# A change to a kernel

A Trainium2 kernel in raw Bass. Each change is traced through the code before it is run; then its result is given, and at the end why.

## The inputs

The reference program's inputs, by name, type and shape:

~~~text
x: float32 [4, 256, 128]
ctx_1024: float32 [4, 256, 128]
g_xattn: float32 [1]
g_ffn: float32 [1]
L0_ffn_router_w: float32 [8, 128]
L0_ffn_actor_w1: float32 [50, 128]
L0_ffn_actor_b1: float32 [50]
L0_ffn_actor_w2: float32 [6, 50]
L0_ffn_actor_b2: float32 [6]
L0_ffn_gate_w: float32 [8, 336, 128]
L0_ffn_up_w: float32 [8, 336, 128]
L0_ffn_down_w: float32 [8, 128, 336]
~~~

## The kernel

This version passes the check below. Parts that the changes do not touch are left out, as marked.

~~~python
from contextlib import ExitStack
import concourse.bass as bass
from concourse import mybir
BATCH, ROWS, DIM = 4, 256, 128
EXPERTS, INNER, MAX_K, ACTOR = 8, 336, 6, 50
P = 128
TILES = BATCH * ROWS // P
HALVES = ROWS // P
LANE_COLS = 16
LANES = ROWS // LANE_COLS
QUAD = 32
LAG = 2
GROUP = 8
RING = 4 * GROUP
STEPS = 288
GROUPS = STEPS // GROUP
TURNS = STEPS // RING
BLOCK = 8
BLOCKS = ROWS // BLOCK
CHUNK_ENDS = [96, 192, 240, 256]
SKEW = LAG * (LANES - 1)
D_WIDTH = ROWS + 2 * SKEW + 4
M_PAD = 32
M_WIDTH = STEPS + M_PAD + 8
SUB = 112
SUBS = INNER // SUB
HALF_TOKENS = BATCH * P
FAR = 1e30
LABEL = 1.0 / 1024
ACTOR_PAD = 64
UNITS = HALVES * EXPERTS
V_TOTAL = UNITS * SUBS
V_SCORES = 4
def v_wide(u):
    return max(SUBS * u + 3, V_SCORES + 1)
def v_scale(u):
    return SUBS * u + 6
def v_turn(h):
    return v_scale((h + 1) * EXPERTS - 1) + (2 if h < HALVES - 1 else 0)
def adds(u):
    return u - u // EXPERTS
C_IDENT, C_DIAG, C_BATCH, C_EARLIER, C_ORDER, C_FIRST, C_MINE, C_PICK = 0, 128, 160, 288, 352, 360, 361, 365
C_WIDTH = 373
H_IDENT, H_LABEL, H_TWICE, H_TWICE2, H_TWICE4 = 0, 128, 384, 640, 896
H_WIDTH = 1152
def build(nc, x_tok, ctx_t, ctx_blk, gates, w_gate, w_up, w_down, w_router, w_a1, b_a1, w_a2, b_a2,
          const32, const16, dist_dram, mask_dram, out):
    F32, F16, F32R = mybir.dt.float32, mybir.dt.float16, mybir.dt.float32r
    ALU, ACT, AX = mybir.AluOpType, mybir.ActivationFunctionType, mybir.AxisListType
    with ExitStack() as stack:
        def sb(name, shape, dtype=F32):
            return stack.enter_context(nc.sbuf_tensor(name, shape, dtype))
        def sem(name):
            return stack.enter_context(nc.semaphore(name))
        x = sb("x", [P, TILES, DIM])
        c32 = sb("c32", [P, C_WIDTH])
        c16 = sb("c16", [P, H_WIDTH], F16)
# ... lines 58 to 67 left out
        bb = sb("bb", [P, TILES])
        entry = sb("entry", [BATCH, BLOCKS])
        gu_hi = sb("gu_hi", [P, EXPERTS, 2, INNER], F32R)
        dn_hi = sb("dn_hi", [SUB, EXPERTS, SUBS * DIM], F32R)
        with nc.sbuf_tensor("gu_w", [P, EXPERTS, 2, INNER], F32) as gu_w, \
                nc.sbuf_tensor("dn_w", [SUB, EXPERTS, SUBS * DIM], F32) as dn_w:
# ... lines 74 to 82 left out
        def sb(name, shape, dtype=F32):
            return alignment.enter_context(nc.sbuf_tensor(name, shape, dtype))
        KT = sb("KT", [P, HALVES, 2, BATCH, ROWS], F16)
# ... lines 86 to 90 left out
        def sb(name, shape, dtype=F32):
            return early.enter_context(nc.sbuf_tensor(name, shape, dtype))
        ctxT = sb("ctxT", [P, BATCH * ROWS])
        ctxsq = sb("ctxsq", [P, BATCH * ROWS])
        ctxsum = sb("ctxsum", [P, BATCH * ROWS])
        sq_junk = sb("sq_junk", [P, DIM])
        xnT = sb("xnT", [P, TILES * P])
        DT = sb("DT", [P, TILES, D_WIDTH])
        Dk = sb("Dk", [P, LANE_COLS, STEPS])
# ... lines 100 to 103 left out
        K = sb("K", [P, LANE_COLS, 2, STEPS + 2], F16)
        early.close()
        def sb(name, shape, dtype=F32):
            return alignment.enter_context(nc.sbuf_tensor(name, shape, dtype))
        notleft = sb("notleft", [P, BLOCK, ROWS], F16)
        up = sb("up", [P, BLOCK, ROWS], F16)
        exit2 = sb("exit2", [P, BLOCK, ROWS], F16)
        upsum = sb("upsum", [P, BLOCK, ROWS], F16)
        lab = sb("lab", [P, 2, ROWS + 1], F16)
        lab_t = sb("lab_t", [P, ROWS], F16)
        lab_e = sb("lab_e", [P, ROWS], F16)
        block_map = sb("block_map", [BATCH, BLOCKS, ROWS], F16)
        junk = sb("junk", [P, ROWS])
        entry0 = sb("entry0", [P, 1])
        junk32 = sb("junk32", [P, BLOCKS])
        within = sb("within", [P, BLOCK, ROWS], F16)
        q = sb("q", [P, BLOCK])
        path = sb("path", [P, BLOCK, ROWS], F32R)
        alignment.close()
        def sb(name, shape, dtype=F32):
            return stack.enter_context(nc.sbuf_tensor(name, shape, dtype))
# ... lines 125 to 149 left out
        bank = [stack.enter_context(nc.psum_tensor(f"bank{i}", [P, 512], F32)) for i in range(8)]
        x_in, ctx_in, c32_in, c16_in, ctxb_in = map(sem, ("x_in", "ctx_in", "c32_in", "c16_in", "ctxb_in"))
        gates_in, weights_in, router_in = map(sem, ("gates_in", "weights_in", "router_in"))
        cleared = sem("cleared")
        ring_clear = sem("ring_clear")
        dve_step = sem("dve_step")
        var_ready, std_ready, xn_ready = map(sem, ("var_ready", "std_ready", "xn_ready"))
        bb_ready, xnT_psum, xnT_ready, ctxsq_ready = map(sem, ("bb_ready", "xnT_psum", "xnT_ready", "ctxsq_ready"))
        ctxsum_psum, ctxsum_ready, act_step = map(sem, ("ctxsum_psum", "ctxsum_ready", "act_step"))
        warm_clear = sem("warm_clear")
        warm = sem("warm")
        gate_psum, gate_ready = map(sem, ("gate_psum", "gate_ready"))
        dot_psum, sqdist_ready, dist_ready = map(sem, ("dot_psum", "sqdist_ready", "dist_ready"))
        dist_stored = [sem(f"dist_stored_{h}") for h in range(HALVES)]
        lanes_in = [sem(f"lanes_in_{h}") for h in range(HALVES)]
        masks_stored = sem("masks_stored")
        dring_ready = sem("dring_ready")
        sweep = sem("sweep")
        diff_ready = sem("diff_ready")
        signs_ready = sem("signs_ready")
        masks_moved = sem("masks_moved")
        w_hi_ready, w_lo_ready = sem("w_hi_ready"), sem("w_lo_ready")
        masks_psum, notleft_ready, up_ready, exit_ready = map(sem, ("masks_psum", "notleft_ready", "up_ready", "exit_ready"))
        up_label_ready, upsum_ready = sem("up_label_ready"), sem("upsum_ready")
        labels_ready, map_moved, entries_ready = map(sem, ("labels_ready", "map_moved", "entries_ready"))
        entry_psum, path_ready, attn_psum, x1_ready = map(sem, ("entry_psum", "path_ready", "attn_psum", "x1_ready"))
        var2_ready, std2_ready, xn2_ready = map(sem, ("var2_ready", "std2_ready", "xn2_ready"))
        xT_psum, xT_ready, xT_hi_ready, xT_lo_ready = map(sem, ("xT_psum", "xT_ready", "xT_hi_ready", "xT_lo_ready"))
        router_psum, actor_psum, actor_ready, choice_psum = map(sem, ("router_psum", "actor_psum", "actor_ready", "choice_psum"))
        shifted_ready, exp_ready = sem("shifted_ready"), sem("exp_ready")
        gu_psum, silu_ready, act_ready, act_hi_ready, act_lo_ready = map(
            sem, ("gu_psum", "silu_ready", "act_ready", "act_hi_ready", "act_lo_ready"))
        down_psum, scaled_ready, acc_ready, out_done = map(sem, ("down_psum", "scaled_ready", "acc_ready", "out_done"))
        ctx_hi_ready, ctx_low, ctx_lo_ready = map(sem, ("ctx_hi_ready", "ctx_low", "ctx_lo_ready"))
        pick_ready, score_ready, scoreT_psum, scoreT_ready = map(
            sem, ("pick_ready", "score_ready", "scoreT_psum", "scoreT_ready"))
# ... lines 186 to 189 left out
        block = stack.enter_context(nc.Block())
        ident = c32[:, C_IDENT:C_IDENT + P]
        ident16 = c16[:, H_IDENT:H_IDENT + P]
        def half16(t, at):
            return t[:, at:at + ROWS]
        units = [(h, e) for h in range(HALVES) for e in range(EXPERTS)]
        @block.sync
        def _(sp):
            sp.dma_start(x[:], x_tok).then_inc(x_in, 16)
            sp.dma_start(c32[:], const32).then_inc(c32_in, 16)
            sp.dma_start(gin[:], gates).then_inc(gates_in, 16)
            for h in range(HALVES):
                sp.wait_ge(dist_ready, BATCH * (h + 1))
                sp.dma_start(bass.AP(dist_dram.tensor, h * P * D_WIDTH,
                                     [[D_WIDTH, P], [ROWS * D_WIDTH, BATCH], [1, D_WIDTH]]),
                             DT[:, h * BATCH:(h + 1) * BATCH, :]).then_inc(dist_stored[h], 16)
            for h in range(HALVES):
                sp.wait_ge(dist_stored[h], 16)
                sp.wait_ge(cleared, 2)
                lane0, step0 = h * LANES // HALVES, h * LAG * LANES // HALVES
                for b in range(BATCH):
                    src = bass.AP(dist_dram.tensor,
                                  b * ROWS * D_WIDTH + lane0 * (LANE_COLS * D_WIDTH - LAG) + SKEW + step0,
                                  [[LANE_COLS * D_WIDTH - LAG, LANES // HALVES], [D_WIDTH, LANE_COLS], [1, STEPS - step0]])
                    lanes = slice(b * QUAD + lane0, b * QUAD + lane0 + LANES // HALVES)
                    sp.dma_start(Dk[lanes, :, step0:STEPS], src).then_inc(lanes_in[h], 16)
            sp.dma_start(c16[:], const16).then_inc(c16_in, 16)
            sp.dma_start(ctxb[:], ctx_blk).then_inc(ctxb_in, 16)
            sp.dma_start(gu_w[:, :, 0, :], w_gate).then_inc(weights_in, 16)
            sp.dma_start(gu_w[:, :, 1, :], w_up).then_inc(weights_in, 16)
            sp.dma_start(dn_w[:], w_down).then_inc(weights_in, 16)
            for dst, src in ((wr[:], w_router), (wa1[:], w_a1), (ba1[:], b_a1), (wa2[0:ACTOR, :], w_a2),
                             (wa2[ACTOR:ACTOR + 1, :], b_a2)):
                sp.dma_start(dst, src).then_inc(router_in, 16)
            begin, sent = 0, 0
            for chunk, end in enumerate(CHUNK_ENDS):
                groups = -(-(end + SKEW) // GROUP)
                upto = groups * GROUP + 1
                sp.wait_ge(signs_ready, 2 * groups)
                for b in range(BATCH):
                    dst = bass.AP(mask_dram.tensor, b * 2 * ROWS * M_WIDTH + sent + M_PAD - 1,
                                  [[2 * LANE_COLS * M_WIDTH - LAG, LANES], [M_WIDTH, 2 * LANE_COLS],
                                   [1, upto - sent]])
                    sp.dma_start(dst, K[b * QUAD:b * QUAD + LANES, :, :, sent:upto]
                                 .rearrange("c j m t -> c (j m) t")).then_inc(masks_stored, 16)
                sp.wait_ge(masks_stored, 16 * BATCH * (chunk + 1))
                for h in range(HALVES):
                    for plane in range(2):
                        src = bass.AP(mask_dram.tensor, (h * P * 2 + plane) * M_WIDTH + M_PAD + begin,
                                      [[2 * M_WIDTH, P], [2 * ROWS * M_WIDTH, BATCH], [1, end - begin]])
                        sp.dma_start(KT[:, h, plane, :, begin:end], src).then_inc(masks_moved, 16)
                begin, sent = end, upto
            sp.wait_ge(labels_ready, 1)
            for b in range(BATCH):
                sp.dma_start(block_map[b:b + 1, :, :], lab[b * BLOCKS:(b + 1) * BLOCKS, 0, 1:ROWS + 1])\
                  .then_inc(map_moved, 16)
            for h in range(HALVES):
                sp.wait_ge(result_ready, h + 1)
                sp.dma_start(out[:, h], result[:, h * BATCH:(h + 1) * BATCH, :]).then_inc(out_done, 16)
            sp.wait_ge(out_done, 16 * HALVES)
        @block.gpsimd
        def _(pool):
            nc.gpsimd.memset(warm_in[:], 0.0).then_inc(warm_clear, 1)
            nc.gpsimd.memset(warm_w[:], 0.0).then_inc(warm_clear, 1)
            nc.gpsimd.memset(ones[:], 1.0).then_inc(cleared, 1)
            nc.gpsimd.memset(Dk[:], FAR).then_inc(cleared, 1)
            nc.gpsimd.memset(K[:, :, :, 0:2], 0.0).then_inc(cleared, 1)
            def group_diffs(q_, group, head):
                s = q_ * GROUP
                pool.wait_ge(sweep, 3 * GROUP * (group + 1))
                if not head or q_ >= 2:
                    pool.wait_ge(signs_ready, group * 2 - 2)
                left = ring[:, s:s + GROUP, 0:LANE_COLS]
                nc.gpsimd.tensor_tensor(out=diff[:, q_ % 2, 0], in0=left, in1=mring[:, s:s + GROUP, :],
                                        op=ALU.subtract).then_inc(diff_ready, 1)
                nc.gpsimd.tensor_tensor(out=diff[:, q_ % 2, 1], in0=left, in1=ring[:, s:s + GROUP, 1:LANE_COLS + 1],
                                        op=ALU.subtract).then_inc(diff_ready, 1)
            for q_ in range(4):
                group_diffs(q_, q_, True)
            pool.wait_ge(ctx_hi_ready, 1)
            nc.gpsimd.tensor_tensor(out=ctxb[:], in0=ctxb[:], in1=ctx_part[:].bitcast(F32), op=ALU.subtract)\
                .then_inc(ctx_low, 1)
            with pool.Fori(1, TURNS) as k:
                for q_ in range(4):
                    group_diffs(q_, k * 4 + q_, False)
                pool.wait_ge(w_hi_ready, k * 2)
                nc.gpsimd.tensor_tensor(out=gu_lo[:, bass.ds(k - 1, 1)], in0=gu_w[:, bass.ds(k - 1, 1)],
                                        in1=gu_hi[:, bass.ds(k - 1, 1)].bitcast(F32), op=ALU.subtract)\
                    .then_inc(w_lo_ready, 1)
                nc.gpsimd.tensor_tensor(out=dn_lo[:, bass.ds(k - 1, 1)], in0=dn_w[:, bass.ds(k - 1, 1)],
                                        in1=dn_hi[:, bass.ds(k - 1, 1)].bitcast(F32), op=ALU.subtract)\
                    .then_inc(w_lo_ready, 1)
            pool.wait_ge(up_label_ready, 1)
            pool.wait_ge(c16_in, 16)
            nc.gpsimd.tensor_tensor(out=upsum[:], in0=upsum[:],
                                    in1=half16(c16, H_TWICE2).unsqueeze(1).to_broadcast([P, BLOCK, ROWS]),
                                    op=ALU.add).then_inc(upsum_ready, 1)
            pool.wait_ge(upsum_ready, 1)
            pool.wait_ge(notleft_ready, BLOCK // 2)
            nc.gpsimd.tensor_tensor(out=exit2[:], in0=upsum[:], in1=notleft[:], op=ALU.mult).then_inc(exit_ready, 1)
            pool.wait_ge(x1_ready, 1)
            nc.gpsimd.memset(actor[32:ACTOR_PAD, :], 1.0).then_inc(actor_ones, 1)
            for u in range(UNITS):
                h, e = units[u]
                if 0 < e < EXPERTS - 1:
                    pool.wait_ge(scaled_ready, u + 1)
                    if e > 1:
                        pool.wait_ge(acc_ready, adds(u) - 1)
                    nc.gpsimd.tensor_tensor(out=acc[:, h], in0=acc[:, h], in1=scaled[:, u % 2], op=ALU.add)\
                        .then_inc(acc_ready, 1)
        @block.scalar
        def _(sc):
            sc.dma_start(ctxT[:], ctx_t).then_inc(ctx_in, 16)
            sc.wait_ge(cleared, 1)
            nc.scalar.activation(std[:], ones[:, 0:TILES], ACT.Sqrt).then_inc(act_step, 1)
            sc.wait_ge(act_step, 1)
# ... lines 306 to 309 left out
            def token_squares(h):
                for n in range(h * BATCH, (h + 1) * BATCH):
                    sc.wait_ge(xn_ready, n + 1)
                    if n:
                        sc.wait_ge(bb_ready, n)
                    nc.scalar.activation(sq_junk[:], xn[:, n, :], ACT.Square, accum_out=bb[:, n:n + 1]).then_inc(bb_ready, 1)
            token_squares(0)
            for h in range(HALVES):
                sc.wait_ge(xnT_psum, BATCH * (h + 1))
                nc.scalar.activation(xnT[:, h * 512:(h + 1) * 512], bank[h][:], ACT.Copy).then_inc(xnT_ready, 1)
            for h in range(2):
                sc.wait_ge(ctxsum_psum, h + 1)
                nc.scalar.activation(ctxsum[:, h * 512:(h + 1) * 512], bank[6 + h][:], ACT.Copy).then_inc(ctxsum_ready, 1)
            token_squares(1)
            for n in range(TILES):
                sc.wait_ge(sqdist_ready, n + 1)
                nc.scalar.activation(DT[:, n, SKEW:SKEW + ROWS], DT[:, n, SKEW:SKEW + ROWS], ACT.Sqrt).then_inc(dist_ready, 1)
            def dist_group(slot, group_start):
                nc.scalar.activation(Dring[:, slot * GROUP:(slot + 1) * GROUP, :].rearrange("p t j -> p j t"),
                                     Dk[:, :, group_start], ACT.Copy).then_inc(dring_ready, 1)
            def sign_group(half, own, after):
                for plane, cols in ((0, own), (1, after)):
                    nc.scalar.activation(K[:, :, plane, cols], diff[:, half, plane].rearrange("p t j -> p j t"), ACT.Sign)\
                        .then_inc(signs_ready, 1)
            for g in range(4):
                sc.wait_ge(lanes_in[0], 16 * BATCH)
                if g >= LAG * LANES // HALVES // GROUP:
                    sc.wait_ge(lanes_in[1], 16 * BATCH)
                dist_group(g, slice(g * GROUP, (g + 1) * GROUP))
            sc.wait_ge(ctxb_in, 16)
            sc.wait_ge(c32_in, 16)
            nc.scalar.activation(ctx_part[:], ctxb[:], ACT.Copy).then_inc(ctx_hi_ready, 1)
            sc.wait_ge(ctx_hi_ready, 1)
            for b in range(BATCH):
# ... lines 344 to 348 left out
            nc.scalar.activation(tg[:], bank[1][:, 0:2], ACT.Tanh).then_inc(gate_ready, 1)
            sc.wait_ge(cleared, 3)
            with sc.Fori(0, TURNS - 1) as k:
                for s in range(4):
                    sc.wait_ge(sweep, k * (12 * GROUP) + 3 * GROUP * (s + 1))
                    dist_group(s, bass.ds(k * RING + (RING + s * GROUP), GROUP))
                    sc.wait_ge(diff_ready, k * 8 + 2 * (s + 1))
                    sign_group(s % 2, bass.ds(k * RING + (s * GROUP + 1), GROUP), bass.ds(k * RING + (s * GROUP + 2), GROUP))
                sc.wait_ge(weights_in, 48)
                nc.scalar.activation(gu_hi[:, bass.ds(k, 1)], gu_w[:, bass.ds(k, 1)], ACT.Copy).then_inc(w_hi_ready, 1)
                nc.scalar.activation(dn_hi[:, bass.ds(k, 1)], dn_w[:, bass.ds(k, 1)], ACT.Copy).then_inc(w_hi_ready, 1)
            sc.wait_ge(ctx_low, 1)
            for b in range(BATCH):
# ... lines 362 to 366 left out
            for pr in range(BLOCK // 2):
                sc.wait_ge(masks_psum, 2 * (pr + 1))
                src = bank[4 + pr][:].bitcast(F16)[:, 0:2 * ROWS].rearrange("p (r j) -> p r j", r=2)
                nc.scalar.activation(up[:, 2 * pr:2 * pr + 2, :], src, ACT.Relu).then_inc(up_ready, 1)
            sc.wait_ge(up_ready, BLOCK // 2)
            nc.scalar.activation(upsum[:], up[:], ACT.Copy, scale=LABEL).then_inc(up_label_ready, 1)
            sc.wait_ge(var2_ready, 1)
            nc.scalar.activation(std[:], var[:], ACT.Sqrt).then_inc(std2_ready, 1)
# ... lines 375 to 377 left out
            def silu_tile(v):
                sc.wait_ge(gu_psum, v + 1)
                if v >= 2:
                    sc.wait_ge(act_ready, v - 1)
                nc.scalar.activation(silu[:, v % 2, :], bank[v % 2][0:SUB, :], ACT.Silu).then_inc(silu_ready, 1)
            def high_part(v):
                sc.wait_ge(act_ready, v + 1)
                if v >= 2 * SUBS:
                    sc.wait_ge(down_psum, v - 2 * SUBS + 1)
                nc.scalar.activation(act_hi[:, v % (2 * SUBS), :], act[:, v % 2, :], ACT.Copy).then_inc(act_hi_ready, 1)
# ... lines 388 to 413 left out
        def _(dve):
            steps = [0]
            def link(ins):
                steps[0] += 1
                ins.then_inc(dve_step, 1)
                dve.wait_ge(dve_step, steps[0])
            def norm(src, own, dst, var_sem, std_sem, out_sem):
                for n in range(TILES):
                    nc.vector.bn_stats(stats[:, n, :], src[:, n, :]).then_inc(dve_step, 1)
                steps[0] += TILES
                dve.wait_ge(dve_step, steps[0])
                for n in range(TILES):
                    nc.vector.bn_aggr(mv[:, n, :], stats[:, n, :]).then_inc(dve_step, 1)
                steps[0] += TILES
                dve.wait_ge(dve_step, steps[0])
                nc.vector.tensor_scalar(var[:], mv[:, :, 1], 1e-5, None, ALU.add).then_inc(var_sem, 1)
                dve.wait_ge(std_sem, 1)
                link(nc.vector.reciprocal(rstd[:], std[:]))
                for n in range(TILES):
                    nc.vector.tensor_scalar(dst[:, n, :], src[:, n, :], mv[:, n, 0:1], rstd[:, n:n + 1],
                                            ALU.subtract, ALU.mult).then_inc(out_sem, 1)
            nc.vector.memset(ring[:], FAR).then_inc(ring_clear, 1)
            nc.vector.memset(DT[:], FAR).then_inc(ring_clear, 1)
            dve.wait_ge(x_in, 16)
            norm(x, None, xn, var_ready, std_ready, xn_ready)
            dve.wait_ge(ring_clear, 2)
            for n in range(TILES):
                b = n % BATCH
                dve.wait_ge(dot_psum, n // 2 * 2 + 2)
                dve.wait_ge(ctxsum_ready, b // 2 + 1)
                link(nc.vector.scalar_tensor_tensor(
                    out=DT[:, n, SKEW:SKEW + ROWS], in0=bank[2 + n // 2][:, (n % 2) * ROWS:(n % 2 + 1) * ROWS], scalar=-2.0,
                    in1=ctxsum[:, b * ROWS:(b + 1) * ROWS], op0=ALU.mult, op1=ALU.add))
                dve.wait_ge(bb_ready, n + 1)
                nc.vector.tensor_scalar(DT[:, n, SKEW:SKEW + ROWS], DT[:, n, SKEW:SKEW + ROWS], bb[:, n:n + 1], 0.0,
                                        ALU.add, ALU.max).then_inc(sqdist_ready, 1)
            quarter = list(range(QUAD))
            mask = [QUAD - 1] + quarter[:-1]
            def sweep_step(u, base, group, head):
                before = (u - 1) % RING
                if u % GROUP == GROUP - 1 and (not head or u == RING - 1):
                    dve.wait_ge(diff_ready, group * 2 - 4)
                if head and u == 0:
                    dve.wait_ge(ring_clear, 2)
                    dve.wait_ge(c32_in, 16)
                else:
                    dve.wait_ge(sweep, base)
                nc.vector.tensor_tensor(out=mring[:, u, :], in0=ring[:, before, 0:LANE_COLS],
                                        in1=ring[:, before, 1:LANE_COLS + 1], op=ALU.min).then_inc(sweep, 1)
                nc.vector.stream_shuffle(out=ring[:, (u + 1) % RING, 0:1], in_=ring[:, before, LANE_COLS:LANE_COLS + 1],
                                         mask=mask).then_inc(sweep, 1)
                if u % GROUP == 0:
                    dve.wait_ge(dring_ready, group + 1)
                dve.wait_ge(sweep, base + 1)
                halo = c32[:, C_FIRST:C_FIRST + 1] if head and u == 0 else ring[:, u, 0:1]
                nc.vector.tensor_tensor_scan(out=ring[:, u, 1:LANE_COLS + 1], data0=mring[:, u, :],
                                             data1=Dring[:, u, :], initial=halo, op0=ALU.min, op1=ALU.add)\
                    .then_inc(sweep, 1)
            for u in range(RING):
                sweep_step(u, 3 * u, u // GROUP, True)
            with dve.Fori(1, TURNS) as k:
                for u in range(RING):
                    sweep_step(u, k * (3 * RING) + 3 * u, k * 4 + u // GROUP, False)
            dve.wait_ge(w_lo_ready, 2 * EXPERTS)
            link(nc.vector.memset(lab[:, :, 0:1], 0.0))
            link(nc.vector.memset(entry[:, BLOCKS - 1:BLOCKS], (2 * ROWS - 1) * LABEL))
            for pr in range(BLOCK // 2):
                dve.wait_ge(masks_psum, 2 * (pr + 1))
                src = bank[pr][:].bitcast(F16)[:, 0:2 * ROWS].rearrange("p (r j) -> p r j", r=2)
                nc.vector.tensor_scalar(notleft[:, 2 * pr:2 * pr + 2, :], src, 0.0, None, ALU.is_ge)\
                    .then_inc(notleft_ready, 1)
            dve.wait_ge(c16_in, 16)
            link(nc.vector.tensor_copy(lab[:, 0, 1:ROWS + 1], half16(c16, H_LABEL)))
            for r in range(BLOCK):
                src, dst = lab[:, r % 2], lab[:, (r + 1) % 2]
                if r % 2 == 0:
                    dve.wait_ge(up_ready, r // 2 + 1)
                    dve.wait_ge(notleft_ready, r // 2 + 1)
                link(nc.vector.tensor_tensor(out=lab_t[:], in0=src[:, 1:ROWS + 1], in1=up[:, r, :], op=ALU.min))
                link(nc.vector.tensor_tensor(out=lab_e[:], in0=lab_t[:], in1=src[:, 0:ROWS], op=ALU.max))
                scan = nc.vector.tensor_tensor_scan(out=dst[:, 1:ROWS + 1], data0=notleft[:, r, :], data1=lab_e[:],
                                                    initial=0.0, op0=ALU.max, op1=ALU.min)
                if r < BLOCK - 1:
                    link(scan)
                else:
                    scan.then_inc(labels_ready, 1)
            dve.wait_ge(map_moved, 16 * BATCH)
            for k in range(BLOCKS - 1, 0, -1):
                if k < BLOCKS - 1:
                    dve.wait_ge(entries_ready, BLOCKS - 1 - k)
                nc.vector.scalar_tensor_tensor(out=junk[0:BATCH, :], in0=c16[0:BATCH, H_LABEL:H_LABEL + ROWS],
                                               scalar=entry[:, k:k + 1], in1=block_map[:, k, :],
                                               op0=ALU.is_equal, op1=ALU.mult,
                                               accum_out=entry[:, k - 1:k]).then_inc(entries_ready, 1)
            dve.wait_ge(entry_psum, 1)
            link(nc.vector.scalar_tensor_tensor(out=junk32[:], in0=bank[6][:, 0:BLOCKS], scalar=1.0,
                                                in1=c32[:, C_DIAG:C_DIAG + BLOCKS], op0=ALU.mult, op1=ALU.mult,
                                                accum_out=entry0[:]))
            dve.wait_ge(exit_ready, 1)
            for r in range(BLOCK - 1, -1, -1):
                if r == BLOCK - 1:
                    link(nc.vector.tensor_scalar(within[:, r, :], half16(c16, H_TWICE), entry0[:, 0:1], None, ALU.is_lt))
                else:
                    link(nc.vector.tensor_scalar(within[:, r, :], half16(c16, H_TWICE2), q[:, r + 1:r + 2], None,
                                                 ALU.is_lt))
                link(nc.vector.tensor_tensor_reduce(out=junk[:], in0=within[:, r, :], in1=exit2[:, r, :], scale=1.0,
                                                    scalar=0.0, op0=ALU.mult, op1=ALU.max, accum_out=q[:, r:r + 1]))
                nc.vector.scalar_tensor_tensor(out=path[:, r, :], in0=half16(c16, H_TWICE4), scalar=q[:, r:r + 1],
                                               in1=within[:, r, :], op0=ALU.is_gt, op1=ALU.mult).then_inc(path_ready, 1)
            dve.wait_ge(gate_ready, 1)
            dve.wait_ge(attn_psum, 1)
            for h in range(HALVES):
                tiles = slice(h * BATCH, (h + 1) * BATCH)
                nc.vector.scalar_tensor_tensor(out=x1[:, tiles, :], in0=bank[h][:].rearrange("p (b d) -> p b d", b=BATCH),
                                               scalar=tg[:, 0:1], in1=x[:, tiles, :], op0=ALU.mult, op1=ALU.add)\
                    .then_inc(x1_ready, 1)
            dve.wait_ge(x1_ready, HALVES)
# ... lines 531 to 539 left out
            def wide(a, n):
                return a.unsqueeze(2).to_broadcast([P, TILES, n])
# ... lines 542 to 558 left out
            def counts():
                dve.wait_ge(choice_psum, 1)
                link(nc.vector.tensor_scalar(choice[:], bank[7][:, 0:64].rearrange("p (n e) -> p n e", n=TILES)[:, :, 0:MAX_K],
                                             -30.0, 30.0, ALU.max, ALU.min))
                link(nc.vector.tensor_reduce(out=best[:], in_=choice[:], axis=AX.X, op=ALU.max))
                link(nc.vector.tensor_tensor(out=first[:], in0=choice[:], in1=wide(best[:], MAX_K), op=ALU.is_equal))
                order = c32[:, C_ORDER:C_ORDER + MAX_K].unsqueeze(1).to_broadcast([P, TILES, MAX_K])
                link(nc.vector.tensor_tensor(out=first[:], in0=first[:], in1=order, op=ALU.mult))
                link(nc.vector.tensor_reduce(out=where[:], in_=first[:], axis=AX.X, op=ALU.max))
                link(nc.vector.tensor_tensor(out=rank[:], in0=rank[:], in1=wide(where[:], EXPERTS), op=ALU.add))
                link(nc.vector.tensor_scalar(rank[:], rank[:], MAX_K + 1.0, tg[:, 1:2], ALU.is_lt, ALU.mult))
            def scores():
                dve.wait_ge(exp_ready, 1)
                link(nc.vector.tensor_reduce(out=total_prob[:], in_=prob[:], axis=AX.X, op=ALU.add))
                link(nc.vector.reciprocal(inv[:], total_prob[:]))
                link(nc.vector.tensor_tensor(out=prob[:], in0=prob[:], in1=wide(inv[:], EXPERTS), op=ALU.mult))
                link(nc.vector.tensor_tensor(out=prob[:], in0=prob[:], in1=rank[:], op=ALU.mult))
                link(nc.vector.tensor_copy(score_r[:], prob[:]))
                link(nc.vector.tensor_copy(score2[:, :, 0:EXPERTS], score_r[:].bitcast(F32)))
                nc.vector.tensor_tensor(out=score2[:, :, EXPERTS:2 * EXPERTS], in0=prob[:], in1=score_r[:].bitcast(F32),
                                        op=ALU.subtract).then_inc(score_ready, 1)
            def product(v):
                dve.wait_ge(silu_ready, v + 1)
                if v >= 2:
                    dve.wait_ge(act_hi_ready, v - 1)
                    dve.wait_ge(act_lo_ready, v - 1)
                nc.vector.tensor_tensor(out=act[:, v % 2, :], in0=silu[:, v % 2, :], in1=bank[2 + v % 2][0:SUB, :],
                                        op=ALU.mult).then_inc(act_ready, 1)
            def low_part(v):
                dve.wait_ge(act_ready, v + 1)
                dve.wait_ge(act_hi_ready, v + 1)
                if v >= 2 * SUBS:
                    dve.wait_ge(down_psum, v - 2 * SUBS + 1)
                slot = v % (2 * SUBS)
                nc.vector.tensor_tensor(out=act_lo[:, slot, :], in0=act[:, v % 2, :],
                                        in1=act_hi[:, slot, :].bitcast(F32), op=ALU.subtract).then_inc(act_lo_ready, 1)
# ... lines 595 to 608 left out
            def finish(h):
                dve.wait_ge(acc_psum, h + 1)
                tiles = slice(h * BATCH, (h + 1) * BATCH)
                nc.vector.tensor_tensor(out=result[:, tiles, :], in0=bank[7][:].rearrange("p (b d) -> p b d", b=BATCH),
                                        in1=x1[:, tiles, :], op=ALU.add).then_inc(result_ready, 1)
            for v in range(v_turn(HALVES - 1) + 1):
                if 1 <= v <= V_TOTAL:
# ... lines 616 to 630 left out
            finish(HALVES - 1)
        @block.tensor
        def _(pe):
            mm = nc.tensor.matmul
            def warm_up(count):
                for _ in range(count):
                    last = mm(bank[0][:], warm_w[:], warm_in[:], start=True, stop=True)
                last.then_inc(warm, 1)
            pe.wait_ge(warm_clear, 2)
            warm_up(8)
            pe.wait_ge(cleared, 1)
            pe.wait_ge(c32_in, 16)
            for n in range(BATCH):
                pe.wait_ge(xn_ready, n + 1)
                nc.tensor.transpose(bank[0][:, n * P:(n + 1) * P], xn[:, n, :], ident).then_inc(xnT_psum, 1)
            pe.wait_ge(ctxsq_ready, 1)
            for h in range(2):
                mm(bank[6 + h][:], ones[:], ctxsq[:, h * 512:(h + 1) * 512], start=True, stop=True).then_inc(ctxsum_psum, 1)
            def dots(h):
                pe.wait_ge(xnT_ready, h + 1)
                for b in range(BATCH):
                    n = h * BATCH + b
                    mm(bank[2 + n // 2][:, (n % 2) * ROWS:(n % 2 + 1) * ROWS], xnT[:, n * P:(n + 1) * P],
                       ctxT[:, b * ROWS:(b + 1) * ROWS], start=True, stop=True).then_inc(dot_psum, 1)
            for n in range(BATCH, TILES):
                pe.wait_ge(xn_ready, n + 1)
                nc.tensor.transpose(bank[1][:, (n - BATCH) * P:(n - BATCH + 1) * P], xn[:, n, :], ident).then_inc(xnT_psum, 1)
            for h in range(HALVES):
                dots(h)
            pe.wait_ge(gates_in, 16)
            mm(bank[1][:, 0:2], ones[0:1, :], gin[:], start=True, stop=True).then_inc(gate_psum, 1)
            pe.wait_ge(c16_in, 16)
            pe.wait_ge(masks_moved, 16 * 2 * HALVES * len(CHUNK_ENDS))
            pe.wait_ge(sqdist_ready, TILES)
            pe.wait_ge(xnT_ready, 2)
            for r in range(BLOCK):
                for plane in range(2):
                    for h in range(HALVES):
                        at = (r % 2) * ROWS + h * P
                        src = KT[:, h, plane].rearrange("p b (k r) -> p (b k) r", r=BLOCK)[:, :, r]
                        last = nc.tensor.transpose(bank[plane * 4 + r // 2][:].bitcast(F16)[:, at:at + P], src, ident16)
                last.then_inc(masks_psum, 1)
            pe.wait_ge(entries_ready, BLOCKS - 1)
            pe.wait_ge(gate_ready, 1)
            mm(bank[6][:, 0:BLOCKS], c32[0:BATCH, C_BATCH:C_BATCH + P], entry[:], start=True, stop=True)\
                .then_inc(entry_psum, 1)
            pe.wait_ge(ctx_hi_ready, 1 + BATCH)
            pe.wait_ge(ctx_lo_ready, BATCH)
            pe.wait_ge(up_ready, BLOCK // 2)
            pe.wait_ge(notleft_ready, BLOCK // 2)
            for i, r in enumerate(range(BLOCK - 1, -1, -1)):
                pe.wait_ge(path_ready, i + 1)
                for h in range(HALVES):
                    tok = path[:, r, h * P:(h + 1) * P]
# ... lines 685 to 692 left out
            def split_mm(dst, w_hi, w_lo, a_hi, a_lo, start, stop):
                mm(dst, w_hi, a_hi, start=start, stop=False)
                mm(dst, w_hi, a_lo, start=False, stop=False)
                return mm(dst, w_lo, a_hi, start=False, stop=stop)
# ... lines 697 to 710 left out
            def down(v):
                u, m = v // SUBS, v % SUBS
                h, e = units[u]
                pe.wait_ge(act_hi_ready, v + 1)
                pe.wait_ge(act_lo_ready, v + 1)
                if m == 0 and u >= 2:
                    pe.wait_ge(scaled_ready, u - 1)
                slot, col = v % (2 * SUBS), slice(m * DIM, (m + 1) * DIM)
                split_mm(bank[4 + u % 2][:], dn_hi[:, e, col], dn_lo[:, e, col], act_hi[:, slot, :], act_lo[:, slot, :],
                         m == 0, m == SUBS - 1).then_inc(down_psum, 1)
# ... lines 721 to 782 left out
    c16 = np.zeros((P, H_WIDTH), np.float16)
# ... lines 784 to 788 left out
def kernel(x, ctx_1024, g_xattn, g_ffn, L0_ffn_router_w, L0_ffn_actor_w1, L0_ffn_actor_b1, L0_ffn_actor_w2,
# ... lines 790 to 794 left out
    c32, c16 = constants()
# ... lines 796 to 813 left out
    aps = [nc.dram_tensor(k, v.shape, mybir.dt.from_np(v.dtype), kind="ExternalInput").ap() for k, v in arrays.items()]
    out = nc.dram_tensor("out", (P, HALVES, BATCH, DIM), mybir.dt.float32, kind="ExternalOutput").ap()
    dist_dram = nc.dram_tensor("dist_dram", (BATCH * ROWS, D_WIDTH), mybir.dt.float32, kind="Internal").ap()
    mask_dram = nc.dram_tensor("mask_dram", (BATCH, ROWS, 2, M_WIDTH), mybir.dt.float16, kind="Internal").ap()
# ... lines 818 to 822 left out
~~~

## The check

Each version is built for the chip and then run in the instruction-level simulator with its race detector on. The run must end, and the outputs must be finite and agree with the reference within bounds. A version can fail by a data race, a semaphore race, a deadlock, NaN or inf, wrong values, a read of memory that it has not written, or a refusal by the build. The simulator fills memory that was never written with NaN and refuses most reads of bytes that still belong to an earlier tile.

## Change 1, to the kernel above

~~~diff
--- before.py
+++ after.py
@@ -28,6 +28,8 @@
 FAR = 1e30
 LABEL = 1.0 / 1024
 ACTOR_PAD = 64
+DMA_BLOCKS = 20
+LOADS_BY_SP = 2
 UNITS = HALVES * EXPERTS
 V_TOTAL = UNITS * SUBS
 V_SCORES = 4
@@ -112,7 +114,7 @@
         lab = sb("lab", [P, 2, ROWS + 1], F16)
         lab_t = sb("lab_t", [P, ROWS], F16)
         lab_e = sb("lab_e", [P, ROWS], F16)
-        block_map = sb("block_map", [BATCH, BLOCKS, ROWS], F16)
+        block_map = sb("block_map", [BATCH, DMA_BLOCKS, ROWS], F16)
         junk = sb("junk", [P, ROWS])
         entry0 = sb("entry0", [P, 1])
         junk32 = sb("junk32", [P, BLOCKS])
@@ -156,12 +158,13 @@
         var_ready, std_ready, xn_ready = map(sem, ("var_ready", "std_ready", "xn_ready"))
         bb_ready, xnT_psum, xnT_ready, ctxsq_ready = map(sem, ("bb_ready", "xnT_psum", "xnT_ready", "ctxsq_ready"))
         ctxsum_psum, ctxsum_ready, act_step = map(sem, ("ctxsum_psum", "ctxsum_ready", "act_step"))
-        warm_clear = sem("warm_clear")
+        warm_clear, crossed = sem("warm_clear"), sem("crossed")
         warm = sem("warm")
         gate_psum, gate_ready = map(sem, ("gate_psum", "gate_ready"))
         dot_psum, sqdist_ready, dist_ready = map(sem, ("dot_psum", "sqdist_ready", "dist_ready"))
         dist_stored = [sem(f"dist_stored_{h}") for h in range(HALVES)]
         lanes_in = [sem(f"lanes_in_{h}") for h in range(HALVES)]
+        lanes_in_pool = [sem(f"lanes_in_pool_{h}") for h in range(HALVES)]
         masks_stored = sem("masks_stored")
         dring_ready = sem("dring_ready")
         sweep = sem("sweep")
@@ -171,7 +174,7 @@
         w_hi_ready, w_lo_ready = sem("w_hi_ready"), sem("w_lo_ready")
         masks_psum, notleft_ready, up_ready, exit_ready = map(sem, ("masks_psum", "notleft_ready", "up_ready", "exit_ready"))
         up_label_ready, upsum_ready = sem("up_label_ready"), sem("upsum_ready")
-        labels_ready, map_moved, entries_ready = map(sem, ("labels_ready", "map_moved", "entries_ready"))
+        labels_ready, map_moved, map_psum, entries_ready = map(sem, ("labels_ready", "map_moved", "map_psum", "entries_ready"))
         entry_psum, path_ready, attn_psum, x1_ready = map(sem, ("entry_psum", "path_ready", "attn_psum", "x1_ready"))
         var2_ready, std2_ready, xn2_ready = map(sem, ("var2_ready", "std2_ready", "xn2_ready"))
         xT_psum, xT_ready, xT_hi_ready, xT_lo_ready = map(sem, ("xT_psum", "xT_ready", "xT_hi_ready", "xT_lo_ready"))
@@ -193,6 +196,12 @@
         def half16(t, at):
             return t[:, at:at + ROWS]
         units = [(h, e) for h in range(HALVES) for e in range(EXPERTS)]
+        def lanes_load(h, b):
+            lane0, step0 = h * LANES // HALVES, h * LAG * LANES // HALVES
+            src = bass.AP(dist_dram.tensor, b * ROWS * D_WIDTH + lane0 * (LANE_COLS * D_WIDTH - LAG) + SKEW + step0,
+                          [[LANE_COLS * D_WIDTH - LAG, LANES // HALVES], [D_WIDTH, LANE_COLS], [1, STEPS - step0]])
+            lanes = slice(b * QUAD + lane0, b * QUAD + lane0 + LANES // HALVES)
+            return Dk[lanes, :, step0:STEPS], src
         @block.sync
         def _(sp):
             sp.dma_start(x[:], x_tok).then_inc(x_in, 16)
@@ -206,13 +215,8 @@
             for h in range(HALVES):
                 sp.wait_ge(dist_stored[h], 16)
                 sp.wait_ge(cleared, 2)
-                lane0, step0 = h * LANES // HALVES, h * LAG * LANES // HALVES
-                for b in range(BATCH):
-                    src = bass.AP(dist_dram.tensor,
-                                  b * ROWS * D_WIDTH + lane0 * (LANE_COLS * D_WIDTH - LAG) + SKEW + step0,
-                                  [[LANE_COLS * D_WIDTH - LAG, LANES // HALVES], [D_WIDTH, LANE_COLS], [1, STEPS - step0]])
-                    lanes = slice(b * QUAD + lane0, b * QUAD + lane0 + LANES // HALVES)
-                    sp.dma_start(Dk[lanes, :, step0:STEPS], src).then_inc(lanes_in[h], 16)
+                for b in range(LOADS_BY_SP):
+                    sp.dma_start(*lanes_load(h, b)).then_inc(lanes_in[h], 16)
             sp.dma_start(c16[:], const16).then_inc(c16_in, 16)
             sp.dma_start(ctxb[:], ctx_blk).then_inc(ctxb_in, 16)
             sp.dma_start(gu_w[:, :, 0, :], w_gate).then_inc(weights_in, 16)
@@ -241,7 +245,7 @@
                 begin, sent = end, upto
             sp.wait_ge(labels_ready, 1)
             for b in range(BATCH):
-                sp.dma_start(block_map[b:b + 1, :, :], lab[b * BLOCKS:(b + 1) * BLOCKS, 0, 1:ROWS + 1])\
+                sp.dma_start(block_map[b:b + 1, :, :], lab[b * BLOCKS:b * BLOCKS + DMA_BLOCKS, 0, 1:ROWS + 1])\
                   .then_inc(map_moved, 16)
             for h in range(HALVES):
                 sp.wait_ge(result_ready, h + 1)
@@ -254,6 +258,11 @@
             nc.gpsimd.memset(ones[:], 1.0).then_inc(cleared, 1)
             nc.gpsimd.memset(Dk[:], FAR).then_inc(cleared, 1)
             nc.gpsimd.memset(K[:, :, :, 0:2], 0.0).then_inc(cleared, 1)
+            for h in range(HALVES):
+                pool.wait_ge(dist_stored[h], 16)
+                pool.wait_ge(cleared, 2)
+                for b in range(LOADS_BY_SP, BATCH):
+                    pool.dma_start(*lanes_load(h, b)).then_inc(lanes_in_pool[h], 16)
             def group_diffs(q_, group, head):
                 s = q_ * GROUP
                 pool.wait_ge(sweep, 3 * GROUP * (group + 1))
@@ -332,9 +341,9 @@
                     nc.scalar.activation(K[:, :, plane, cols], diff[:, half, plane].rearrange("p t j -> p j t"), ACT.Sign)\
                         .then_inc(signs_ready, 1)
             for g in range(4):
-                sc.wait_ge(lanes_in[0], 16 * BATCH)
-                if g >= LAG * LANES // HALVES // GROUP:
-                    sc.wait_ge(lanes_in[1], 16 * BATCH)
+                for h in range(1 if g < LAG * LANES // HALVES // GROUP else HALVES):
+                    sc.wait_ge(lanes_in[h], 16 * LOADS_BY_SP)
+                    sc.wait_ge(lanes_in_pool[h], 16 * (BATCH - LOADS_BY_SP))
                 dist_group(g, slice(g * GROUP, (g + 1) * GROUP))
             sc.wait_ge(ctxb_in, 16)
             sc.wait_ge(c32_in, 16)
@@ -437,16 +446,19 @@
             dve.wait_ge(x_in, 16)
             norm(x, None, xn, var_ready, std_ready, xn_ready)
             dve.wait_ge(ring_clear, 2)
-            for n in range(TILES):
-                b = n % BATCH
-                dve.wait_ge(dot_psum, n // 2 * 2 + 2)
-                dve.wait_ge(ctxsum_ready, b // 2 + 1)
-                link(nc.vector.scalar_tensor_tensor(
-                    out=DT[:, n, SKEW:SKEW + ROWS], in0=bank[2 + n // 2][:, (n % 2) * ROWS:(n % 2 + 1) * ROWS], scalar=-2.0,
-                    in1=ctxsum[:, b * ROWS:(b + 1) * ROWS], op0=ALU.mult, op1=ALU.add))
-                dve.wait_ge(bb_ready, n + 1)
-                nc.vector.tensor_scalar(DT[:, n, SKEW:SKEW + ROWS], DT[:, n, SKEW:SKEW + ROWS], bb[:, n:n + 1], 0.0,
-                                        ALU.add, ALU.max).then_inc(sqdist_ready, 1)
+            for n in range(TILES + 1):
+                if n < TILES:
+                    b = n % BATCH
+                    dve.wait_ge(dot_psum, n // 2 * 2 + 2)
+                    dve.wait_ge(ctxsum_ready, b // 2 + 1)
+                    nc.vector.scalar_tensor_tensor(
+                        out=DT[:, n, SKEW:SKEW + ROWS], in0=bank[2 + n // 2][:, (n % 2) * ROWS:(n % 2 + 1) * ROWS], scalar=-2.0,
+                        in1=ctxsum[:, b * ROWS:(b + 1) * ROWS], op0=ALU.mult, op1=ALU.add).then_inc(crossed, 1)
+                if n:
+                    tile = DT[:, n - 1, SKEW:SKEW + ROWS]
+                    dve.wait_ge(crossed, n)
+                    dve.wait_ge(bb_ready, n)
+                    nc.vector.tensor_scalar(tile, tile, bb[:, n - 1:n], 0.0, ALU.add, ALU.max).then_inc(sqdist_ready, 1)
             quarter = list(range(QUAD))
             mask = [QUAD - 1] + quarter[:-1]
             def sweep_step(u, base, group, head):
@@ -477,32 +489,44 @@
             dve.wait_ge(w_lo_ready, 2 * EXPERTS)
             link(nc.vector.memset(lab[:, :, 0:1], 0.0))
             link(nc.vector.memset(entry[:, BLOCKS - 1:BLOCKS], (2 * ROWS - 1) * LABEL))
-            for pr in range(BLOCK // 2):
+            dve.wait_ge(c16_in, 16)
+            link(nc.vector.tensor_copy(lab[:, 0, 1:ROWS + 1], half16(c16, H_LABEL)))
+            def not_left(pr):
                 dve.wait_ge(masks_psum, 2 * (pr + 1))
                 src = bank[pr][:].bitcast(F16)[:, 0:2 * ROWS].rearrange("p (r j) -> p r j", r=2)
                 nc.vector.tensor_scalar(notleft[:, 2 * pr:2 * pr + 2, :], src, 0.0, None, ALU.is_ge)\
                     .then_inc(notleft_ready, 1)
-            dve.wait_ge(c16_in, 16)
-            link(nc.vector.tensor_copy(lab[:, 0, 1:ROWS + 1], half16(c16, H_LABEL)))
+            not_left(0)
             for r in range(BLOCK):
                 src, dst = lab[:, r % 2], lab[:, (r + 1) % 2]
-                if r % 2 == 0:
-                    dve.wait_ge(up_ready, r // 2 + 1)
-                    dve.wait_ge(notleft_ready, r // 2 + 1)
-                link(nc.vector.tensor_tensor(out=lab_t[:], in0=src[:, 1:ROWS + 1], in1=up[:, r, :], op=ALU.min))
+                dve.wait_ge(up_ready, r // 2 + 1)
+                nc.vector.tensor_tensor(out=lab_t[:], in0=src[:, 1:ROWS + 1], in1=up[:, r, :], op=ALU.min)\
+                  .then_inc(dve_step, 1)
+                if r % 2 and r < BLOCK - 1:
+                    not_left(r // 2 + 1)
+                steps[0] += 1
+                dve.wait_ge(dve_step, steps[0])
                 link(nc.vector.tensor_tensor(out=lab_e[:], in0=lab_t[:], in1=src[:, 0:ROWS], op=ALU.max))
+                dve.wait_ge(notleft_ready, r // 2 + 1)
                 scan = nc.vector.tensor_tensor_scan(out=dst[:, 1:ROWS + 1], data0=notleft[:, r, :], data1=lab_e[:],
                                                     initial=0.0, op0=ALU.max, op1=ALU.min)
                 if r < BLOCK - 1:
                     link(scan)
                 else:
                     scan.then_inc(labels_ready, 1)
-            dve.wait_ge(map_moved, 16 * BATCH)
             for k in range(BLOCKS - 1, 0, -1):
+                if k >= DMA_BLOCKS:
+                    i = BLOCKS - 1 - k
+                    dve.wait_ge(map_psum, i // 2 * 2 + 2)
+                    block_labels = bank[i // 2][0:BATCH, (i % 2) * ROWS:(i % 2 + 1) * ROWS]
+                else:
+                    block_labels = block_map[:, k, :]
+                if k == DMA_BLOCKS - 1:
+                    dve.wait_ge(map_moved, 16 * BATCH)
                 if k < BLOCKS - 1:
                     dve.wait_ge(entries_ready, BLOCKS - 1 - k)
                 nc.vector.scalar_tensor_tensor(out=junk[0:BATCH, :], in0=c16[0:BATCH, H_LABEL:H_LABEL + ROWS],
-                                               scalar=entry[:, k:k + 1], in1=block_map[:, k, :],
+                                               scalar=entry[:, k:k + 1], in1=block_labels,
                                                op0=ALU.is_equal, op1=ALU.mult,
                                                accum_out=entry[:, k - 1:k]).then_inc(entries_ready, 1)
             dve.wait_ge(entry_psum, 1)
@@ -510,16 +534,19 @@
                                                 in1=c32[:, C_DIAG:C_DIAG + BLOCKS], op0=ALU.mult, op1=ALU.mult,
                                                 accum_out=entry0[:]))
             dve.wait_ge(exit_ready, 1)
+            def path_row(r):
+                nc.vector.scalar_tensor_tensor(out=path[:, r, :], in0=half16(c16, H_TWICE4), scalar=q[:, r:r + 1],
+                                               in1=within[:, r, :], op0=ALU.is_gt, op1=ALU.mult).then_inc(path_ready, 1)
             for r in range(BLOCK - 1, -1, -1):
-                if r == BLOCK - 1:
-                    link(nc.vector.tensor_scalar(within[:, r, :], half16(c16, H_TWICE), entry0[:, 0:1], None, ALU.is_lt))
-                else:
-                    link(nc.vector.tensor_scalar(within[:, r, :], half16(c16, H_TWICE2), q[:, r + 1:r + 2], None,
-                                                 ALU.is_lt))
+                table, bound = (H_TWICE2, q[:, r + 1:r + 2]) if r < BLOCK - 1 else (H_TWICE, entry0[:, 0:1])
+                nc.vector.tensor_scalar(within[:, r, :], half16(c16, table), bound, None, ALU.is_lt).then_inc(dve_step, 1)
+                steps[0] += 1
+                if r < BLOCK - 1:
+                    path_row(r + 1)
+                dve.wait_ge(dve_step, steps[0])
                 link(nc.vector.tensor_tensor_reduce(out=junk[:], in0=within[:, r, :], in1=exit2[:, r, :], scale=1.0,
                                                     scalar=0.0, op0=ALU.mult, op1=ALU.max, accum_out=q[:, r:r + 1]))
-                nc.vector.scalar_tensor_tensor(out=path[:, r, :], in0=half16(c16, H_TWICE4), scalar=q[:, r:r + 1],
-                                               in1=within[:, r, :], op0=ALU.is_gt, op1=ALU.mult).then_inc(path_ready, 1)
+            path_row(0)
             dve.wait_ge(gate_ready, 1)
             dve.wait_ge(attn_psum, 1)
             for h in range(HALVES):
@@ -637,7 +664,7 @@
                     last = mm(bank[0][:], warm_w[:], warm_in[:], start=True, stop=True)
                 last.then_inc(warm, 1)
             pe.wait_ge(warm_clear, 2)
-            warm_up(8)
+            warm_up(14)
             pe.wait_ge(cleared, 1)
             pe.wait_ge(c32_in, 16)
             for n in range(BATCH):
@@ -659,6 +686,9 @@
                 dots(h)
             pe.wait_ge(gates_in, 16)
             mm(bank[1][:, 0:2], ones[0:1, :], gin[:], start=True, stop=True).then_inc(gate_psum, 1)
+            pe.wait_ge(warm, 1)
+            pe.wait_ge(signs_ready, 2 * GROUPS)
+            warm_up(16)
             pe.wait_ge(c16_in, 16)
             pe.wait_ge(masks_moved, 16 * 2 * HALVES * len(CHUNK_ENDS))
             pe.wait_ge(sqdist_ready, TILES)
@@ -670,6 +700,12 @@
                         src = KT[:, h, plane].rearrange("p b (k r) -> p (b k) r", r=BLOCK)[:, :, r]
                         last = nc.tensor.transpose(bank[plane * 4 + r // 2][:].bitcast(F16)[:, at:at + P], src, ident16)
                 last.then_inc(masks_psum, 1)
+            pe.wait_ge(labels_ready, 1)
+            pe.wait_ge(up_ready, BLOCK // 2)
+            for k in range(BLOCKS - 1, DMA_BLOCKS - 1, -1):
+                i = BLOCKS - 1 - k
+                mm(bank[i // 2][0:BATCH, (i % 2) * ROWS:(i % 2 + 1) * ROWS], ident16[:, k::BLOCKS], lab[:, 0, 1:ROWS + 1],
+                   start=True, stop=True).then_inc(map_psum, 1)
             pe.wait_ge(entries_ready, BLOCKS - 1)
             pe.wait_ge(gate_ready, 1)
             mm(bank[6][:, 0:BLOCKS], c32[0:BATCH, C_BATCH:C_BATCH + P], entry[:], start=True, stop=True)\
~~~

### Trace

1. Hunks, in order.
- Constants DMA_BLOCKS = 20 and LOADS_BY_SP = 2.
- `block_map` becomes [4, 20, 256] F16.
- New semaphores: `crossed`, `lanes_in_pool` (two), `map_psum`.
- `lanes_load` helper; SP loads b = 0, 1 and Pool b = 2, 3 into `Dk`; ACT waits on both counts.
- SP's `block_map` copies carry 20 partitions of `lab` each.
- The DVE distance loop is software-pipelined on `DT`.
- The `lab` copy moves ahead of the mask reads; `not_left(pr)` is interleaved into the label loop.
- Entry loop reads banks 0 to 5 for k >= 20.
- `path_row` is deferred by one row.
- PE: `warm_up(14)`, a second `warm_up(16)` on bank 0, and twelve selection matmuls.

2. Does the split load cover the same bytes? For h=1, lane0 = 8 and step0 = 16; b=2 gives partitions 72..79, as the removed code did. SP covers b=0,1 and Pool b=2,3. Each pair adds 32, and ACT waits for `16 * LOADS_BY_SP` = 32 and `16 * (BATCH - LOADS_BY_SP)` = 32, the full sums. The test `g < LAG * LANES // HALVES // GROUP` is g < 2, so g = 0, 1 wait for h=0 only and read steps 0..15, while the h=1 loads write from step 16. No overlap.

3. Pool's side: `pool.wait_ge(cleared, 2)` covers the memsets of `ones` and `Dk`, and `dist_stored[h]` covers the DRAM rows. Could Pool block something that `dist_stored[1]` needs? That needs `dist_ready` 8, fed by DVE, PE and ACT; their Pool inputs (`ones`, warm tensors) are issued before the loads. `group_diffs` comes later and needs the sweep, which needs the loads. No cycle. These are plain fp32 copies, and the Trainium skill's DMA page allows plain local copies from GpSimd.

4. Distance loop. n=0: bank 2 to DT[0], crossed 1. n=1: DT[1], then `wait_ge(crossed, 1)`, `bb_ready` 1, and DT[0] is finished. n=4 needs `dot_psum` 6, finishing DT[3]. n=8: only DT[7], crossed 8. Does waiting for dots one tile ahead make a cycle? ACT produces xnT and ctxsum before it waits for any `sqdist_ready`, and PE's dots need only xnT. It closes. Bank reads still wait for both dots of their bank.

5. The `lab` copy no longer follows `masks_psum`, so an alias with an early tensor is possible, because `early.close()` precedes `lab`. Offsets from the region's start: ctxT 0, ctxsq 4096, ctxsum 8192, sq_junk 12288, xnT 12800, DT 16896, Dk 27136 to 45568, and K later. New ones: notleft 0, up 4096, exit2 8192, upsum 12288, lab 16384 to 17412. So `lab` lies over the end of xnT and the start of DT, not over K, which SP may still be reading. PE's reads of xnT ended by `dot_psum` 8, which DVE waited for. DT's store ended before `dist_stored`, hence before `lanes_in`, `dring_ready` and the sweep's wait on it. Allocation padding would shift these by little, and K is tens of KiB away.

6. The smaller `block_map` (16384 to 10240 bytes per partition) moves junk, within, q and path down by 6144. path then ends near 42.2 KiB in decimal thousands, inside Dk. Dk's last reader is ACT's `dist_group`; DVE consumed every `dring_ready` before these writes. SP's write to block_map follows `labels_ready`.

7. Label loop. r=0: lab_t uses up row 0 after `up_ready` 1, then lab_e, then the scan after `notleft_ready` 1 from `not_left(0)`. r=1 issues `not_left(1)`, r=3 `not_left(2)`, r=5 `not_left(3)`; r=6 waits for `notleft_ready` 4. The split link still does inc, `steps[0] += 1`, wait, so lab_e sees lab_t. The scan is linked, so lab_e and src are free for the next row. r=7 writes lab[:, 0].

8. Second warm-up. `signs_ready` 2 * 36 = 72 is the count SP's last chunk also asks for (ceil(286/8) = 36). PE has already sent `gate_psum`, and nothing in the sweep waits for a later PE instruction. Bank 0's reader, ACT's xnT copy, was awaited by `xnT_ready` in `dots`. `pe.wait_ge(warm, 1)` precedes the second increment. Where `warm_w` and `warm_in` are declared is left out.

9. Selection matmuls. k=31 takes columns 31, 63, 95, 127: lhsT [128, 4], rhs [128, 256], output [4, 256] fp32 at half of bank 0. Row b becomes lab[32b + k], the partition the DMA took. k=30 fills the other half; k=20 is i=11, bank 5. Both operands are F16 in SBUF and each product is by 1 or 0, so values stay exact. A second `start=True` in one bank clears bits, not data, as the PSUM page of the Trainium skill states; each group is one matmul, so nothing is lost.

10. Bank conflicts there? Banks 0 to 3 were read by `not_left`, complete before `labels_ready` through the `notleft_ready` 4 wait; banks 4 and 5 by ACT, covered by `up_ready` 4. DVE's i=0 waits for `map_psum` 2, i=1 also 2, i=11 for 12, so both writes of a bank are done before it is read. Then PE writes bank 6 only after `entries_ready` 31. The later users of banks 0 to 5 follow that wait.

11. Entry loop: one PSUM input, in1, beside SBUF c16, which is legal for DVE. k=19 waits for `map_moved` 64 and indexes block_map up to 19. entry[k] waits for `entries_ready` 31 - k, which also orders junk.

12. Path: r=7 uses H_TWICE and entry0, and no q[8] is formed. At r=6 `within[6]` is issued, then `path_row(7)` reads q[7] and within[7], both awaited. `path_row(0)` ends the sequence after its link. PE's order 7 to 0 matches `path_ready`.

13. Weighing: no fault was found. The riskiest new access is DVE's read of banks 0 to 5 while PE fills them, closed by `dve.wait_ge(map_psum, i // 2 * 2 + 2)`; next the early `lab` write, closed by the offsets and `dring_ready`. The forecast is that the version passes.

Verdict before the run: it passes the check (chance of passing: 88 in 100).

### Result

The version passed the check.

## Why change 1 passed

A near version failed with a data race:

~~~text
PsumBankConflict: PSUM bank conflict (core 0): DVE READ(bank0) and the earlier PE WRITE(bank0) both use PSUM bank 0, partitions 0-31, and nothing orders them: the earlier instruction is PE instruction #83 and engine DVE is only synchronized with PE instructions through #82.
Prior Instruction I-2295 :  PE Matmult out=[dt.float32@bank0_set+256:[[512, 4], [1, 256]]] in=[dt.float16@lab_set+1:[[514, 128], [1, 256]], dt.float16@c16_set+30:[[1152, 128], [32, 4]]] start_tensor_calc=True stop_tensor_calc=True tile_size=(128, 32) tile_position=(0, 0)  update:S[map_psum]++1
[cut]
~~~

From that version to this one:

~~~diff
--- before.py
+++ after.py
@@ -518,5 +518,5 @@
                 if k >= DMA_BLOCKS:
                     i = BLOCKS - 1 - k
-                    dve.wait_ge(map_psum, i + 1)
+                    dve.wait_ge(map_psum, i // 2 * 2 + 2)
                     block_labels = bank[i // 2][0:BATCH, (i % 2) * ROWS:(i % 2 + 1) * ROWS]
                 else:
~~~

The place most easily broken is the new handoff in the entry loop. PE's selection matmuls put two blocks into one bank: k=31 and k=30 fill the two halves of bank 0, on to k=21 and k=20 in bank 5. DVE reads each half while PE goes on to the next matmul. The line that keeps it right is `dve.wait_ge(map_psum, i // 2 * 2 + 2)`: for i=0 it asks for 2, so both writes into bank 0 are complete before the first read.

The near version waited for `i + 1`. At i=0 that is 1, which covers only the first matmul. The message names the second: output `bank0_set+256`, weights from `c16_set+30`, so k=30, with DVE synchronized only through the PE instruction before it. The bytes are disjoint, but bank and partitions 0-31 are the same.

The rule is in the message and in the Trainium skill's PSUM page alike: two engines on one bank and quadrant must be ordered, whatever the address. That page reports `PSUM_COLLISION` on trn2; neither version was run on a chip.

In the other direction, PE refills banks 0 to 5 only after `labels_ready`, which follows DVE's reads of banks 0 to 3, and after `up_ready` 4, which covers ACT's reads of banks 4 and 5.

The trace in hindsight. The forecast was right. Steps 10 and 13 decided it: the wait asks for 2 at i=0 and i=1 and for 12 at i=11, so a bank is read only after both its writes, and the near version's failure confirms that this line is what matters. Step 9 takes `ident16` to be an identity, which `constants` fills in left-out lines; the pass bears this out for the values. Steps 5 and 6 place tensors by sums without seeing any padding; recounted that way, without padding, `lab` spans 16384 to 17412 and `path` ends at 42152, and the pass shows no conflict there.

To carry over. When PE packs two results into one PSUM bank and another engine reads them as they arrive, check that the wait before the first read counts every write to that bank and quadrant that PE does not hold back until after the reads, not only the write of the bytes read.
